# A change to a kernel

A Trainium2 kernel in raw Bass. Each change is traced through the code before it is run; then its result is given, and at the end why.

## The inputs

From the reference program:

~~~python
kernel_name = 'mk_vit_tower_d1_tok_img256_r4_304ad4'
~~~

The reference program's inputs, by name, type and shape:

~~~text
x: float32 [4, 64, 64, 64]
L0_tok_conv1_w: float32 [16, 64]
L0_tok_conv1_b: float32 [16]
L0_tok_bn_gamma: float32 [16]
L0_tok_bn_beta: float32 [16]
L0_tok_bn_mean: float32 [16]
L0_tok_bn_var: float32 [16]
L0_tok_conv2_w: float32 [9, 16]
L0_tok_conv2_b: float32 [9]
L0_attn_Wq: float32 [64, 64]
L0_attn_bq: float32 [64]
L0_attn_Wk: float32 [64, 64]
L0_attn_bk: float32 [64]
L0_attn_Wv: float32 [64, 64]
L0_attn_bv: float32 [64]
L0_ffn_router_w: float32 [32, 64]
L0_ffn_router_b: float32 [32]
L0_ffn_W1: float32 [32, 64, 16]
L0_ffn_b1: float32 [32, 16]
L0_ffn_W2: float32 [32, 16, 64]
L0_ffn_b2: float32 [32, 64]
~~~

## The kernel

This version passes the check below. Parts that the changes do not touch are left out, as marked.

~~~python
import numpy as np
import concourse.bass as bass
from concourse import mybir
from contextlib import ExitStack
F32 = mybir.dt.float32
BF16 = mybir.dt.bfloat16
I32 = mybir.dt.int32
ALU = mybir.AluOpType
ACT = mybir.ActivationFunctionType
AX_X = mybir.AxisListType.X
ds = bass.ds
B, C, IMG, W = 4, 64, 64, 64
O, TAPS = 16, 9
D = W
HH = 2
TILES = IMG // HH
S = TILES * 128
QB = 1024
BT = QB // 128
NQ = S // QB
BLOCKS = B * NQ
PAIRS = TILES // 2
E, H = 32, 16
FT = E * H // 128
RING = 4
GRING = NQ + 1
HRING = NQ + 2
SCALE = float(D) ** -0.5
EPS = 1e-5
BIG = 2.0 ** 100
RSQRT_SEED = float(0x5F3759DF)
SAFE_SCORE = 60.0
BIAS_AT = 4
DB = D + 1
GUARD_STEPS = 4
SAFE_VALUE = SAFE_SCORE / (SCALE * (D + BIAS_AT ** 2))
ONCE = dict(w2c=TAPS * 128, wqm=128, wqb=128, wkm=128, wkb=128,
            w1m=E * H, w1b=E * H, mask=E * H, rm=E, rb=E, wvm=130, wvb=130)
KEPT = dict(w1c=128, bn=5, b2c=TAPS, ident=128, w2=FT * D, b2=D, desc=E, e0=128)
def columns(parts):
    at, out = 0, {}
    for name, n in parts.items():
        out[name] = (at, at + n)
        at += n
    return out, at
ONCE_AT, ONCE_N = columns(ONCE)
KEPT_AT, KEPT_N = columns(KEPT)
NONE = ("sum", "ln", "pow", "aw", "z")
CHOSEN_BY_DMA = range(3, BLOCKS - 2)
USUAL, FIRST_TAP, TAP_PLACES = 0, 1, 6
AT_THE_END = {f"{name}@{BLOCKS - 2}": k for name, k in (("hid0", 7), ("hid1", 8), ("hid2", 7), ("hid3", 8), ("o2", 9))}
AT_THE_END |= {f"{name}@{BLOCKS - 1}": k for name, k in (("hid1", 7), ("hid2", 8), ("o2", 9))}
PLACES = 10
CHUNK = 3
CHUNKS = TAPS // CHUNK
SLOTS = 2
PAIRED = range(1, BLOCKS, 2)
def at(i, names):
    return [f"{n}@{i}" for n in names.split()] if 0 <= i < BLOCKS else []
HALF = PAIRS // 2
def attention(n, g):
    if n > 1:
        return n, g
    return g // HALF, n * HALF + g % HALF
ASKED = PAIRS // NQ - 1
def begins(n, g):
    return g == 0 or n < 2 and g == HALF
def ends(n, g):
    return g == PAIRS - 1 or n < 2 and g == HALF - 1
def opening_groups():
    first = "tap0 tap1 tap2 tap3 tap4 tap5"
    return {
        -1: [*at(0, "c1 " + first), *at(1, "cc cv"), *at(0, "tap6 tap7 tap8 pow0 aw pow1 pow2"), *at(3, "cc"),
             *at(0, "pow3 pow4 pow5"), *at(3, "cv"), *at(0, "xt g")],
        0: at(1, "sum0 sum1 sum2 ln"),
        3: at(1, "xt"),
        4: [*at(1, "g"), *at(2, "sum0 sum1 sum2 ln")],
        HALF: at(3, "sum0 sum1 sum2 ln"),
        10: at(2, "xt"),
        11: at(2, "g"),
# ... lines 81 to 85 left out
def merged(*plans):
    return {g: [f for p in plans for f in p.get(g, [])] for g in range(-1, PAIRS + 1)}
def second_groups():
    return {0: at(4, "sum0 sum1 sum2 ln"), 4: [*at(4, "xt"), *at(5, "sum0 sum1 sum2 ln")],
            5: at(4, "g"), 6: at(7, "cc"), 7: at(7, "cv"), HALF: at(0, "z"), 9: at(5, "xt"), 10: at(5, "g"), 11: at(0, "pz"),
            13: at(6, "sum0 sum1"), 15: at(0, "yt")}
def third_groups():
    return {-1: at(1, "z"), 0: at(0, "lg"), 2: at(0, "ot"), 3: at(1, "pz"), 4: [*at(0, "hid0"), *at(6, "sum2 ln")],
            5: at(0, "hid1"), 6: at(0, "hid2"), 7: at(0, "hid3"), 8: at(1, "yt"), 9: at(0, "o2"), 10: at(1, "lg"),
            11: at(6, "xt"), 12: at(6, "g"), 13: [*at(1, "ot"), *at(7, "sum0 sum1")], 14: at(0, "fin"),
            15: at(1, "hid0"), 16: at(1, "hid1")}
def fourth_groups():
    return {-1: at(2, "z"), 0: at(1, "hid2"), 1: at(1, "hid3"), 2: at(2, "pz"), 3: at(1, "o2"), 4: [*at(9, "cc"), *at(7, "sum2 ln")],
            5: at(2, "yt"), 6: at(2, "lg"), 7: at(1, "fin"), 8: at(7, "xt"), 9: at(7, "g"),
            10: [*at(2, "ot"), *at(8, "sum0 sum1")], 11: at(2, "hid0"), 12: at(2, "hid1"), 13: at(2, "hid2"),
            14: at(2, "hid3"), 15: at(2, "o2"), 16: at(9, "cv")}
def usual_groups(n):
    m, i, j = n - 1, n + NQ, n + NQ + 1
    pair = {4: at(j + 1, "cc"), 7: at(j + 1, "cv")} if j + 1 in PAIRED else {}
    groups = merged({-1: at(m, "z"), 1: at(m - 1, "fin"), 2: at(m, "pz"), 4: at(i, "sum2"), 5: at(m, "yt"),
                     6: at(m, "lg"), 7: at(i, "ln")}, pair,
                    {8: at(m, "ot"), 9: at(i, "xt"), 10: [*at(i, "g"), *at(j, "sum0 sum1")]})
    if m in CHOSEN_BY_DMA:
        return merged(groups, {12: at(m, "hid0"), 13: at(m, "hid1"), 14: at(m, "hid2"), 15: at(m, "hid3"), 16: at(m, "o2")})
    return groups
def last_groups():
    m = BLOCKS - 1
    return merged({-1: at(m, "z"), 2: at(m, "pz"), 3: at(m - 1, "hid0 hid1 hid2 hid3 o2"), 5: at(m, "yt"), 6: at(m, "lg"),
                   7: at(m - 1, "fin"), 8: at(m, "ot"), 9: at(m, "hid0 hid1 hid2 hid3"), 15: at(m, "o2"),
                   16: at(m, "fin")})
def whole_plan():
    return [opening_groups(), second_groups(), third_groups(), fourth_groups(),
            *(usual_groups(n) for n in range(4, BLOCKS)), last_groups()]
def split(fill):
    name, i = fill.split("@")
    return name, int(i)
# ... lines 122 to 137 left out
def vit_block_kernel(nc, x, once, kept, out):
    filters = nc.dram_tensor("filters", (BLOCKS, HH, TAPS, BT * W), F32).ap()
    choices = nc.dram_tensor("choices", (BLOCKS, E, 2, 512), BF16).ap()
    plan = whole_plan()
    places = Places(plan)
    with ExitStack() as ctx:
        def sb(name, shape, dt=F32):
            return ctx.enter_context(nc.sbuf_tensor(name, shape, dt))
        def sem(name):
            return ctx.enter_context(nc.semaphore(name))
        xin = sb("xin", [128, 2, TILES + 2, W])
# ... lines 149 to 172 left out
        stat = sb("stat", [128, 8, BT])
        ones = sb("ones", [128, 128])
        ident_bf = sb("ident_bf", [128, 128], BF16)
        centred_qk = sb("centred_qk", [64, 2, DB])
        row_mean = sb("row_mean", [64, 2])
        power = sb("power", [DB, 2, DB])
        first_scale = sb("first_scale", [128, 1])
        flag = sb("flag", [128, 1], I32)
        g_tile = sb("g_tile", [128, 2, 128])
        max4 = sb("max4", [128, 2, 4])
        neg_max = sb("neg_max", [128, TILES])
        w = sb("w", [128, KEPT_N])
        conv1_w = sb("conv1_w", [128, 64])
        conv2_w = sb("conv2_w", [128, 64])
        w1 = sb("w1", [128, E * H])
# ... lines 188 to 193 left out
        wqk = sb("wqk", [64, 2, 128])
# ... lines 195 to 203 left out
        scores = ctx.enter_context(nc.psum_tensor("scores", [128, 2, QB], F32))
        z_ps = ctx.enter_context(nc.psum_tensor("z_ps", [128, 2, 512], F32))
        both = ctx.enter_context(nc.psum_tensor("both", [128, 2, 512], F32))
# ... lines 207 to 209 left out
        kept_loaded, once_loaded, once_rest_loaded = sem("kept_loaded"), sem("once_loaded"), sem("once_rest_loaded")
        kept_first_loaded, qk_loaded = sem("kept_first_loaded"), sem("qk_loaded")
        x_first_loaded = sem("x_first_loaded")
        x_loaded = [sem("x_loaded0"), sem("x_loaded1")]
        qk_weights_ready, a_written, a_ready = sem("qk_weights_ready"), sem("a_written"), sem("a_ready")
        bn_ready, conv_weights_ready = sem("bn_ready"), sem("conv_weights_ready")
        constants_ready, pool_weights_ready = sem("constants_ready"), sem("pool_weights_ready")
        filled = [sem(f"filled{k}") for k in range(PLACES)]
        drained = [sem(f"drained{k}") for k in range(PLACES)]
        scores_ready, probs_ready, pv_done = sem("scores_ready"), sem("probs_ready"), sem("pv_done")
        scores_ready_again, probs_ready_again = sem("scores_ready_again"), sem("probs_ready_again")
        pv_done_again = sem("pv_done_again")
        z_copied = sem("z_copied")
# ... lines 223 to 231 left out
        centred_ready, power_written, power_read = sem("centred_ready"), sem("power_written"), sem("power_read")
        flag_ready, first_scale_ready = sem("flag_ready"), sem("first_scale_ready")
# ... lines 234 to 238 left out
        def groups_of(n):
            return [(g, plan[n].get(g, [])) for g in range(-1, PAIRS + 1)]
        def blocks_with(i):
            return [k for k in (i, i + 1) if k < BLOCKS]
        def filters_stored_with(i):
            return 16 * HH * min(i + i % 2, BLOCKS - 1)
        def slot_of(i, part):
            nth = (i - 1) * CHUNKS + part
            return nth % SLOTS, nth // SLOTS
        def half_of(c):
            return slice(256 * c, 256 * c + 256)
        def g_copies(i):
            return g_copied[i % GRING], 32 * ((i - NQ) // GRING + 1)
        def rows_of(r):
            return slice(64 * r, 64 * r + 64)
        @block.sync
        def _(sp):
            def load_image(b, lo, hi, loaded):
                for half in range(HH):
                    r0, r1 = max(lo, 1 - half), min(hi, TILES + 2 - half)
                    i0 = half * TILES + r0 - 1
                    sp.dma_start(xin[half * C:(half + 1) * C, b % 2, r0:r1, :],
                                 x[b, :, i0:i0 + r1 - r0, :]).then_inc(loaded, 16)
            def store_block(m):
                fin = f"fin@{m}"
                sp.wait_ge(drained[places.of[fin]], places.nth[fin])
                for half in range(HH):
                    rows = out.rearrange("b (c h q t) w -> b q h c (t w)", c=C, h=HH, q=NQ)
                    sp.dma_start(rows[m // NQ, m % NQ, half, :, :],
                                 out_sb[half * C:(half + 1) * C, m % 2, :, :].rearrange("c t w -> c (t w)")
                                 ).then_inc(out_stored[m % 2], 16)
            def store_filters(i):
                cv = f"cv@{i}"
                sp.wait_ge(drained[places.of[cv]], places.nth[cv])
                for k in blocks_with(i):
                    for half in range(HH):
                        sp.dma_start(filters[k, half, :, :], filters_sb[half * 64:half * 64 + TAPS, half ^ (k - i), :]
                                     ).then_inc(filters_stored, 16)
            def spread_choices(i):
                ot = f"ot@{i}"
                sp.wait_ge(drained[places.of[ot]], places.nth[ot])
                for c in range(2):
                    sp.dma_start(choices[i, :, c, :], onehot_t[64 * c:64 * c + E, :]).then_inc(choices_stored, 16)
                sp.wait_ge(choices_stored, 32 * (i - CHOSEN_BY_DMA[0] + 1))
                for f in range(FT):
                    rows = choices[i, f * 128 // H:(f + 1) * 128 // H, :, :].rearrange("e c n -> e (c n)")
# ... lines 285 to 287 left out
            def spread_filters(i, parts=range(CHUNKS)):
                sp.wait_ge(filters_stored, filters_stored_with(i))
                for part in parts:
                    slot, before = slot_of(i, part)
                    if before:
                        sp.wait_ge(filters_used[slot], before)
                    for half in range(HH):
                        rows = filters[i, half, part * CHUNK:(part + 1) * CHUNK, :]
# ... lines 296 to 298 left out
            def copy_queries(i):
                g = f"g@{i}"
                sp.wait_ge(drained[places.of[g]], places.nth[g])
                for c in range(2):
                    part = g_t[:, i % GRING, :, half_of(c)]
                    sp.dma_start(part[rows_of(1 - c)], part[rows_of(c)]).then_inc(g_copied[i % GRING], 16)
            def load_next_image(n):
                sp.wait_ge(xn_ready, NQ * (n // NQ + 1))
                load_image(n // NQ + 2, 0, TILES + 2, x_loaded[n // NQ % 2])
            first, taps, rest_of_it = KEPT_AT["b2c"][1], ONCE_AT["w2c"][1], ONCE_AT["wkb"][1]
            sp.dma_start(w[:, 0:first], kept[:, 0:first]).then_inc(kept_first_loaded, 16)
            load_image(0, 0, BT + 2, x_first_loaded)
            sp.dma_start(staged[:, 0:taps], once[:, 0:taps]).then_inc(once_loaded, 16)
            sp.dma_start(staged[0:D, taps:rest_of_it], once[0:D, taps:rest_of_it]).then_inc(qk_loaded, 16)
            load_image(0, BT + 2, TILES + 2, x_loaded[0])
            sp.dma_start(w[:, first:], kept[:, first:]).then_inc(kept_loaded, 16)
            load_image(1, 0, TILES + 2, x_loaded[1])
            sp.dma_start(staged[:, rest_of_it:], once[:, rest_of_it:]).then_inc(once_rest_loaded, 16)
            store_filters(1)
            store_filters(3)
# ... lines 319 to 345 left out
                    store_filters(NQ + 5)
            for k in range(2):
                sp.wait_ge(out_stored[k], 32 * BLOCKS // 2)
        @block.gpsimd
        def _(pool):
            P = nc.gpsimd
            P.memset(keys[:, :, :, 0:1], 1.0)
            P.memset(y_block[:, :, 0:1], 1.0)
            P.memset(ones[:, :], 1.0)
            P.memset(conv1_w[:, :], 0.0)
            P.memset(conv2_w[:, :], 0.0)
            pool.drain()
            P.engine_nop().then_inc(constants_ready, 1)
            pool.wait_ge(kept_first_loaded, 16)
            for r in range(2):
                P.tensor_copy(conv1_w[rows_of(r), 0:O], keep["w1c"][rows_of(r), r * O:(r + 1) * O])
            pool.wait_ge(once_loaded, 16)
            for r in range(2):
                P.tensor_copy(conv2_w[64 * r:64 * r + O, 0:TAPS],
                              load["w2c"][64 * r:64 * r + O].rearrange("p (t c) -> p t c", c=128)[:, :, 0])
            pool.drain()
            P.engine_nop().then_inc(conv_weights_ready, 1)
            P.memset(mask_w[:, :], 0.0)
            P.memset(b2_parts[:, :, :], 0.0)
            pool.drain()
            pool.wait_ge(qk_loaded, 16)
            P.tensor_tensor(wqk[:, 0, :], load["wqm"][0:64], load["wqb"][0:64], ALU.subtract)
            P.tensor_tensor(wqk[:, 1, :], load["wkm"][0:64], load["wkb"][0:64], ALU.subtract)
            pool.drain()
            P.tensor_scalar(centred_qk[:, :, D], wqk[:, :, 0], 1.0 / BIAS_AT, None,
                            ALU.mult).then_inc(qk_weights_ready, 1)
            pool.wait_ge(kept_loaded, 16)
            P.tensor_copy(ident_bf[:, :], ident)
            pool.drain()
            P.tensor_copy(b2_bf[:, 0, :], keep["b2"][0:E, :])
            pool.drain()
            P.tensor_tensor(b2_rest[:, 0, :], keep["b2"][0:E, :], b2_bf[:, 0, :], ALU.subtract)
            pool.drain()
            P.tensor_copy(b2_bf[:, 1, :], b2_rest[:, 0, :])
            pool.drain()
            P.tensor_tensor(b2_rest[:, 1, :], b2_rest[:, 0, :], b2_bf[:, 1, :], ALU.subtract)
            pool.drain()
            P.tensor_copy(b2_bf[:, 2, :], b2_rest[:, 1, :])
            pool.drain()
            for r in range(2):
                P.tensor_copy(b2_parts[64 * r:64 * r + E, 0, :], b2_bf[:, 0, :])
                pool.drain()
                P.tensor_copy(b2_parts[64 * r + E:64 * r + 2 * E, 0, :], b2_bf[:, 1, :])
                pool.drain()
                P.tensor_copy(b2_parts[64 * r:64 * r + E, 1, :], b2_bf[:, 2, :])
                pool.drain()
            pool.wait_ge(once_rest_loaded, 16)
            P.tensor_tensor(wv_w[:, :], load["wvm"], load["wvb"], ALU.subtract)
            P.tensor_tensor(router_w[:, :], load["rm"], load["rb"], ALU.subtract)
            P.tensor_tensor(w1[:, :], load["w1m"], load["w1b"], ALU.subtract)
            for r in range(2):
                P.tensor_copy(mask_w[64 * r:64 * r + E, :], load["mask"][0:E])
                pool.drain()
            P.engine_nop().then_inc(pool_weights_ready, 1)
        @block.tensor
        def _(pe):
            T = nc.tensor
            def wait_free(fill):
                if places.earlier[fill]:
                    wait_drained(places.earlier[fill])
            def wait_drained(fill):
                pe.wait_ge(drained[places.of[fill]], places.nth[fill])
            def power_step(k):
                if k == 0:
                    pe.wait_ge(centred_ready, 1)
                    wait_drained("tap4@0")
                    T.matmul(z_ps[0:DB, 0, 0:DB], centred_qk[:, 0, :], centred_qk[:, 1, :], start=True,
                             stop=True).then_inc(power_written, 1)
                else:
                    pe.wait_ge(power_read, k)
                    before = power[:, (k - 1) % 2, :]
                    rows, lhs = (128, ones[0:DB, :]) if k > GUARD_STEPS else (DB, before)
                    T.matmul(z_ps[0:rows, 0, k % 2 * DB:(k % 2 + 1) * DB], lhs, before, start=True,
                             stop=True).then_inc(power_written, 1)
            def turn(tiles, ident=ident):
                for j in range(BT // 2):
                    for h in range(2):
                        for a in range(2):
                            last = T.matmul(both[rows_of(a), h, j * 64:(j + 1) * 64], tiles[2 * j + a][rows_of(h)],
                                            ident[rows_of(h), rows_of(h)], start=True, stop=True)
                return last
            def fill(full):
# ... lines 433 to 435 left out
                elif name == "aw":
                    wait_drained("tap5@0")
                    T.matmul(z_ps[:, 1, 0:128], wqk[:, 0, :], wqk[:, 1, :], start=True,
                             stop=True).then_inc(a_written, 1)
                if name.startswith(NONE):
                    return
# ... lines 442 to 445 left out
                if name == "c1":
                    pe.wait_ge(x_first_loaded, 32)
                    T.matmul(mine[:, 0, :], keep["w1c"], xin[:, 0, 1:BT + 1, :], start=True, stop=True).then_inc(done, 1)
                elif name.startswith("tap"):
                    t = int(name[3:])
# ... lines 451 to 454 left out
                    T.matmul(mine, load["w2c"][rows, t * 128:(t + 1) * 128], conv1_first[rows, :], start=True,
                             stop=True).then_inc(done, 1)
                elif name == "cc":
                    if i == 1:
# ... lines 459 to 560 left out
            def score(n, g, c):
                i, k = attention(n, g)
                for r in range(2):
                    for h in range(2):
                        last = T.matmul(scores[rows_of(h), c, r * 512:(r + 1) * 512],
                                        keys_t[rows_of(r), i // NQ % 2, k * 128 + 64 * h:k * 128 + 64 * h + 64],
                                        g_t[rows_of(r), i % GRING, c, :], start=True, stop=True)
                return last
            def into_z(n, g):
                i, k = attention(n, g)
                for r in range(2):
                    for h in range(2):
                        for c in range(2):
                            last = T.matmul(z_ps[rows_of(c), h, :], keys[rows_of(h), i // NQ % 2, 2 * k + r, :],
                                            probs[rows_of(h), (2 * g + c) % RING, r * 512:(r + 1) * 512],
                                            start=(begins(n, g) and r == 0), stop=(ends(n, g) and r == 1))
                return last
            def usual_score(n, g):
                for c in range(2):
                    unit = (n * PAIRS + g) * 2 + c
                    if unit > 1:
                        pe.wait_ge(probs_ready, unit - 1)
                    score(n, g, c).then_inc(scores_ready, 1)
            def usual_weigh(n, g):
                if begins(n, g) and (n or g):
                    if n < 2:
                        pe.wait_ge(z_kept, 2 * n + g // HALF)
                    else:
                        pe.wait_ge(z_copied, n)
                pe.wait_ge(probs_ready, (n * PAIRS + g) * 2 + 2)
                into_z(n, g).then_inc(pv_done, 1)
# ... lines 592 to 607 left out
            def find_max(b):
# ... lines 609 to 619 left out
                def shift(q):
                    for r in range(2):
                        pe.wait_ge(diag_ready, (q + NQ * b) * 2 + (r + 1))
                        if q + b:
                            pe.wait_ge(shifted_copied, (q + NQ * b) * 2 + (r - 1))
                        T.matmul(both[:, r, :], a_w[rows_of(r), :],
                                 keys_t[rows_of(r), b % 2, q * 512:(q + 1) * 512], start=True, stop=False)
                        T.matmul(both[:, r, :], keep["e0"], diag[:, r, :, :].rearrange("p j n -> p (j n)"),
                                 start=False, stop=True).then_inc(shifted_ready, 1)
                for k, count in enumerate(places.before_block[max(1, NQ * b)]):
                    if count:
                        pe.wait_ge(drained[k], count)
                pe.wait_ge(probs_ready, max(2 * PAIRS * NQ * b, 2 * ASKED + 2))
                tile(0)
                with pe.Fori(1, TILES // 2) as r:
# ... lines 635 to 639 left out
            def shift_if_needed(b):
                pe.wait_ge(flag_ready, 1)
                with pe.If(pe.value_load(flag[0:1, 0:1], min_val=0, max_val=1)):
                    if b == 0:
# ... lines 644 to 660 left out
            def group(n, g, names):
                if n < BLOCKS and 0 <= g < PAIRS:
                    i, k = attention(n, g)
                    if n < 2 and i == 0 and k % (PAIRS // NQ) == 0:
                        wait_drained(f"xt@{k // (PAIRS // NQ)}")
                    if k == 0:
                        wait_drained(f"g@{i}")
                        if i >= NQ:
                            pe.wait_ge(*g_copies(i))
                    if n == 0 and g == 0:
                        pe.wait_ge(flag_ready, 1)
                    usual_score(n, g)
                if g == 0 and n:
                    usual_weigh(n - 1, PAIRS - 1)
                at_once = n < 2 and g == HALF
                if at_once:
                    usual_weigh(n, g - 1)
                for full in names:
                    fill(full)
                if n < BLOCKS and 0 < g < PAIRS and not at_once:
                    usual_weigh(n, g - 1)
            pe.wait_ge(kept_first_loaded, 16)
            for n in range(BLOCKS + 1):
                b = n // NQ
                if n % NQ == 0 and 0 < b < B:
                    wait_drained(f"xt@{n + NQ - 1}")
                    wait_drained(f"g@{n + NQ - 1}")
                    for k in range(n, n + NQ):
# ... lines 689 to 698 left out
        def _(act):
            A = nc.scalar
            MINE = ("c1", "cc", "cv", "xt", "yt", "g", "lg", "ot", "hid")
            def keep_part(n, g):
                if begins(n, g) and 0 < n * PAIRS + g < 2 * PAIRS:
                    act.wait_ge(pv_done, n * PAIRS + g)
                    A.copy(z_part[:, 2 * n + g // HALF - 1, :, :], z_ps[:, :, :]).then_inc(z_kept, 1)
            def drain(full):
                name, i = split(full)
                if name.startswith("pow") and int(name[3:]) <= GUARD_STEPS:
                    k = int(name[3:])
                    act.wait_ge(power_written, k + 1)
                    A.activation(power[:, k % 2, :], z_ps[0:DB, 0, k % 2 * DB:(k % 2 + 1) * DB],
                                 ACT.Square if k == GUARD_STEPS else ACT.Copy,
                                 scale=1.0 if k else 1.0 / SAFE_VALUE).then_inc(power_read, 1)
                elif name == "aw":
                    act.wait_ge(a_written, 1)
                    A.copy(a_w[:, :], z_ps[:, 1, 0:128]).then_inc(a_ready, 1)
                if name == "o2" and i >= BLOCKS - 2:
                    k = places.of[full]
                    act.wait_ge(filled[k], places.nth[full])
                    A.copy(o2_sb[:, :], place[k][:, 0, :]).then_inc(lower_copied, 1)
                if name.startswith(NONE) or not name.startswith(MINE):
                    return
                if name.startswith("hid") and i in CHOSEN_BY_DMA:
                    return
                k = places.of[full]
                mine, done = place[k], drained[k]
                turned = both[:, :, 0:BT // 2 * 64].rearrange("p h (j n) -> p h j n", n=64)
                def in_order(cols):
                    return cols.rearrange("p (j h n) -> p h j n", h=2, n=64)
                act.wait_ge(filled[k], places.nth[full])
                if name == "c1":
                    A.activation(conv1_first[:, :], mine[:, 0, :], ACT.Relu, bias=bn[:, 1:2],
                                 scale=bn[:, 0:1]).then_inc(done, 1)
                elif name == "cc":
                    A.activation(conv1[:, :, :], both[:, :, :], ACT.Relu, bias=bn[:, 1:2],
                                 scale=bn[:, 0:1]).then_inc(done, 1)
                elif name == "cv":
                    if i > 1:
                        act.wait_ge(filters_stored, filters_stored_with(i - 1))
                    A.copy(filters_sb[:, :, :], both[:, :, :]).then_inc(done, 1)
                elif name == "xt":
                    A.copy(in_order(keys_t[:, i // NQ % 2, i % NQ * 512:(i % NQ + 1) * 512]), turned).then_inc(done, 1)
                elif name == "yt":
                    A.copy(in_order(y_t[:, :]), turned).then_inc(done, 1)
                elif name == "g" and i < NQ:
                    A.copy(g_t[:, i % GRING, :, :], both[:, :, :]).then_inc(done, 1)
                elif name == "g":
                    for c in range(2):
                        last = A.copy(g_t[rows_of(c), i % GRING, :, half_of(c)], both[rows_of(c), :, 0:256])
                    last.then_inc(done, 1)
                elif name == "lg":
                    A.copy(logits[:, :, :].rearrange("p (j r) e -> p r j e", r=2),
                           both[:, :, 0:BT // 2 * E].rearrange("p r (j e) -> p r j e", e=E)).then_inc(done, 1)
                elif name == "ot":
                    A.copy(in_order(onehot_t[:, :]), turned).then_inc(done, 1)
                else:
                    mine_of = slice(0, 1 if i == BLOCKS - 1 else 2)
                    A.activation(hidden[:, int(name[3:]), mine_of, :], mine[:, mine_of, :], ACT.Relu).then_inc(done, 1)
            def exponentiate(n, g):
                for c in range(2):
                    unit = (n * PAIRS + g) * 2 + c
                    act.wait_ge(scores_ready, unit + 1)
                    if unit >= RING:
                        act.wait_ge(pv_done, (unit - RING) // 2 + 1)
                    A.activation(probs[:, unit % RING, :], scores[:, c, :], ACT.Exp,
                                 scale=first_scale[:, 0:1] if n == 0 and g <= ASKED else SCALE).then_inc(probs_ready, 1)
                keep_part(n, g)
            def exponentiate_again(g, c):
                unit = 2 * g + c
                act.wait_ge(scores_ready_again, unit + 1)
                if unit >= RING:
                    act.wait_ge(pv_done_again, (unit - RING) // 2 + 1)
                A.activation(probs[:, unit % RING, :], scores[:, c, :], ACT.Exp,
                             scale=SCALE).then_inc(probs_ready_again, 1)
            def find_max(b):
                def tile(r, t):
                    for u in range(2):
                        if t or u:
                            if not (b == 0 and t == 0 and u == 1):
                                act.wait_ge(max_scores_ready, (r + 16 * b) * 8 + (4 * u - 4))
                        A.copy(g_tile[:, u, :], tiles_of_g(b, r, u)).then_inc(g_tile_ready, 1)
                def tiles_of_g(b, r, u):
                    flat = g_t[:, :, u, :].rearrange("p k n -> p k n")
                    return flat[:, (r // (BT // 2) + NQ * b) % GRING, (r % (BT // 2)) * 128:(r % (BT // 2)) * 128 + 128]
                act.drain()
                if b:
                    for k in range(NQ * b, NQ * b + NQ):
                        act.wait_ge(*g_copies(k))
                for r in range(TILES // 2):
                    tile(r, r)
                for q in range(NQ):
                    for r in range(2):
                        act.wait_ge(shifted_ready, (q + NQ * b) * 2 + (r + 1))
                        A.copy(g_t[:, (NQ * b + q) % GRING, r, :], both[:, r, :]).then_inc(shifted_copied, 1)
                act.drain()
            def shift_if_needed(b):
                act.wait_ge(flag_ready, 1)
                with act.If(act.value_load(flag[0:1, 0:1], min_val=0, max_val=1)):
                    if b == 0:
# ... lines 800 to 804 left out
                    if b == 0:
                        for g in range(ASKED + 1):
                            for c in range(2):
                                exponentiate_again(g, c)
                        act.wait_ge(pv_done_again, ASKED + 1)
                        for g in range(ASKED + 1, PAIRS):
                            exponentiate(0, g)
# ... lines 812 to 820 left out
            def group(n, g, names):
                if n < BLOCKS and 0 <= g < PAIRS:
                    if n == 0 and g == 0:
                        act.wait_ge(first_scale_ready, 1)
                    exponentiate(n, g)
                for full in names:
                    drain(full)
            act.wait_ge(constants_ready, 1)
            A.activation(table_loaded[:, :], ones[0:1, 0:1], ACT.Relu)
            act.wait_ge(bn_ready, 1)
            for n in range(BLOCKS + 1):
                if n % NQ == 0 and 0 < n // NQ < B:
                    shift_if_needed(n // NQ)
                for g, names in groups_of(n):
# ... lines 835 to 840 left out
        def _(dve):
            V = nc.vector
            MINE = ("tap", "pz", "o2", "fin")
            def settle():
                dve.drain()
            def wide(v, n):
                return v.unsqueeze(v.ndim).broadcast_to([*v.shape, n])
            def rsqrt(dst, v, half):
                V.tensor_scalar(half.bitcast(I32), v.bitcast(I32), 1, None, ALU.logical_shift_right)
                settle()
                V.tensor_scalar(dst.bitcast(I32), half.bitcast(I32), -1.0, RSQRT_SEED, ALU.mult, ALU.add)
                settle()
                for _ in range(3):
                    V.scalar_tensor_tensor(half, dst, -0.5, dst, ALU.mult, ALU.mult)
                    settle()
                    V.tensor_tensor(half, half, v, ALU.mult)
                    settle()
                    V.scalar_tensor_tensor(dst, half, 1.5, dst, ALU.add, ALU.mult)
                    settle()
            total, var, scratch, rstd = (stat[:, k, :] for k in range(4))
            def normalise(src):
                V.reduce_sum(total, src, AX_X)
                settle()
                V.scalar_tensor_tensor(centred[:, :, :], wide(total, D), -1.0 / D, src, ALU.mult, ALU.add)
                settle()
                V.tensor_tensor(squares[:, :, :], centred[:, :, :], centred[:, :, :], ALU.mult)
                settle()
                V.reduce_sum(total, squares[:, :, :], AX_X)
                settle()
                V.tensor_scalar(var, total, 1.0 / D, EPS, ALU.mult, ALU.add)
                settle()
                rsqrt(rstd, var, scratch)
            def write_normalised(dst):
                return V.tensor_tensor(dst[:, :, 1:D], centred[:, :, 1:D], wide(rstd, D - 1), ALU.mult)
            def residual(i):
                slot = i % HRING
                return hres[:, slot * BT:(slot + 1) * BT, :]
            def layernorm(i):
                settle()
                normalise(residual(i))
                write_normalised(keys[:, i // NQ % 2, i % NQ * BT:(i % NQ + 1) * BT, :]).then_inc(xn_ready, 1)
            def first_best(i):
                dve.wait_ge(drained[places.of[f"lg@{i}"]], places.nth[f"lg@{i}"])
                best = stat[:, 5, :]
                V.reduce_max(best, logits[:, :, :], AX_X)
# ... lines 886 to 903 left out
                product = V.scalar_tensor_tensor(dst, flt, keep["b2c"][:, t:t + 1], pix, ALU.add, ALU.mult)
                if sources_free is not None:
                    product.then_inc(sources_free, 1)
                settle()
                if t:
                    V.tensor_tensor(mine[:, :, lo:hi], mine[:, :, lo:hi], dst, ALU.add)
            def judge():
                norm, safe = stat[:, 6, 0:1], stat[:, 7, 0:1]
                dve.wait_ge(power_written, GUARD_STEPS + 2)
                k = GUARD_STEPS + 1
                V.reduce_sum(norm, z_ps[:, 0, k % 2 * DB:(k % 2 + 1) * DB], AX_X)
                settle()
                V.tensor_scalar(safe, norm, 1.0, None, ALU.is_le)
                settle()
                V.tensor_scalar(first_scale[:, :], safe, SCALE, None, ALU.mult).then_inc(first_scale_ready, 1)
                V.tensor_scalar(flag[:, :], safe, -1.0, 1.0, ALU.mult, ALU.add).then_inc(flag_ready, 1)
            def whole_z(i):
                if i == 0:
                    dve.wait_ge(z_kept, 3)
                    V.tensor_tensor(z_part[:, 0, :, :], z_part[:, 0, :, :], z_part[:, 2, :, :], ALU.add)
                    settle()
                    V.tensor_tensor(z_sb[:, :], z_part[:, 0, 0, :], z_part[:, 0, 1, :], ALU.add).then_inc(z_copied, 1)
                elif i == 1:
                    V.tensor_tensor(z_part[:, 0, 0, :], z_part[:, 1, 0, :], z_part[:, 1, 1, :], ALU.add)
                    settle()
                    dve.wait_ge(pv_done, 2 * PAIRS)
                    V.tensor_tensor(z_sb[:, :], z_part[:, 0, 0, :], z_ps[:, 0, :], ALU.add)
                    settle()
                    V.tensor_tensor(z_sb[:, :], z_sb[:, :], z_ps[:, 1, :], ALU.add).then_inc(z_copied, 1)
                else:
                    dve.wait_ge(pv_done, (i + 1) * PAIRS)
                    V.tensor_copy(z_sb[:, :], z_ps[:, 0, :])
                    settle()
                    V.tensor_tensor(z_sb[:, :], z_sb[:, :], z_ps[:, 1, :], ALU.add).then_inc(z_copied, 1)
            def drain(full):
                name, i = split(full)
                if name == "z":
                    whole_z(i)
                    return
                if name.startswith("pow"):
                    if int(name[3:]) > GUARD_STEPS:
                        judge()
                    return
                if name.startswith("sum"):
                    part = int(name[3:])
                    slot, before = slot_of(i, part)
                    settle()
                    if part == 0:
                        dve.wait_ge(x_loaded[i // NQ % 2], 32 * (i // NQ // 2 + 1))
                    dve.wait_ge(filters_loaded[slot], 32 * (before + 1))
                    for t in range(CHUNK):
                        tap(i, part * CHUNK + t, filter_ring[:, slot, t, :],
# ... lines 956 to 963 left out
                if name.startswith("hid") and i in CHOSEN_BY_DMA:
                    f, k = int(name[3:]), places.of[full]
                    dve.wait_ge(choices_loaded, 16 * FT * (i - CHOSEN_BY_DMA[0] + 1))
                    dve.wait_ge(filled[k], places.nth[full])
                    V.scalar_tensor_tensor(hidden[:, f, :, :], place[k][:, :, :], 0.0, chosen[:, f, :, :], ALU.max,
                                           ALU.mult).then_inc(drained[k], 1)
                    return
                if name.startswith("hid") and i == BLOCKS - 1:
                    f, k = int(name[3:]), places.of[full]
                    dve.wait_ge(filled[k], places.nth[full])
                    V.tensor_scalar(hidden[:, f, 1, :], place[k][:, 1, :], 0.0, None, ALU.max).then_inc(upper_hidden, 1)
                    return
                if not name.startswith(MINE):
                    return
                k = places.of[full]
                mine, done = place[k], drained[k]
                if full == "tap0@0":
                    dve.wait_ge(x_first_loaded, 32)
                if full == "tap6@0":
                    dve.wait_ge(qk_weights_ready, 1)
                    V.reduce_sum(row_mean[:, :], wqk[:, :, 1:D], AX_X)
                    settle()
                    V.tensor_scalar(centred_qk[:, :, 0], row_mean[:, :], -1.0 / D, None, ALU.mult)
                    V.scalar_tensor_tensor(centred_qk[:, :, 1:D], wide(row_mean[:, :], D - 1), -1.0 / D,
                                           wqk[:, :, 1:D], ALU.mult, ALU.add).then_inc(centred_ready, 1)
                dve.wait_ge(filled[k], places.nth[full])
                if name.startswith("tap"):
                    t = int(name[3:])
                    tap(i, t, mine, done)
                    if t == TAPS - 1:
                        layernorm(i)
# ... lines 995 to 1008 left out
                elif name == "o2":
# ... lines 1010 to 1012 left out
                    else:
                        dve.wait_ge(lower_copied, i - (BLOCKS - 3))
                    V.tensor_tensor(o2_sb[:, :], o2_sb[:, :], mine[:, 1, :], ALU.add).then_inc(done, 1)
                else:
                    if i > 1:
                        dve.wait_ge(out_stored[i % 2], 32 * (i // 2))
                    for r in range(2):
                        by_half = [t[:, i % 2].rearrange("p (j r) w -> p j r w", r=2)[:, :, r] for t in (out_sb, h2)]
# ... lines 1021 to 1023 left out
            def find_max(b):
                def tile(r):
                    for u in range(2):
                        for part in range(4):
                            dve.wait_ge(max_scores_ready, (r + 16 * b) * 8 + (4 * u + part + 1))
                            V.reduce_max(max4[:, u, part:part + 1], scores[:, part % 2, :],
                                         AX_X).then_inc(max_scores_read, 1)
                        settle()
                        V.tensor_reduce(neg_max[:, ds(r * 2 + u, 1)], max4[:, u, :], AX_X, ALU.max, negate=True)
                def shift(q):
                    for r in range(2):
                        if q + b:
                            dve.wait_ge(shifted_ready, (q + NQ * b) * 2 + (r - 1))
                        mine = neg_max[:, q * BT:(q + 1) * BT].rearrange("p (j a) -> p j a", a=2)[:, :, r]
                        V.tensor_tensor(diag[:, r, :, :], ident.unsqueeze(1).broadcast_to([128, 4, 128]),
                                        wide(mine, 128), ALU.mult).then_inc(diag_ready, 1)
                with dve.Fori(0, TILES // 2) as r:
                    tile(r)
# ... lines 1042 to 1044 left out
            def shift_if_needed(b):
                dve.wait_ge(flag_ready, 1)
                with dve.If(dve.value_load(flag[0:1, 0:1], min_val=0, max_val=1)):
                    find_max(b)
                with dve.Else():
                    dve.sem_inc(max_scores_read, 4 * TILES)
                    dve.sem_inc(diag_ready, S // 512)
# ... lines 1052 to 1073 left out
def _pack(parts, at, n):
    buf = np.zeros((128, n), np.float32)
    for name, a in parts.items():
        lo, hi = at[name]
        buf[:a.shape[0], lo:hi] = a.reshape(a.shape[0], -1)
    return buf
def _less_row0(w, bias):
    main, base = np.array(w), np.zeros_like(w)
    main[0] = bias
    base[1:] = w[0:1]
    return main, base
def kernel(**inputs):
# ... lines 1086 to 1094 left out
    def twice(m, axis):
        return np.concatenate([m, m], axis)
    def value_diag(m, one):
        v = np.zeros((128, 130), np.float32)
        for k in range(2):
            v[64 * k:64 * k + 64, 65 * k:65 * k + 64] = m
            v[64 * k, 65 * k + 64] = one
        return v
# ... lines 1103 to 1119 left out
    kept = _pack(dict(ident=np.eye(128, dtype=np.float32), w1c=w1c.reshape(128, 128), w2=w2,
                      b2=a["L0_ffn_b2"], desc=np.tile(np.arange(E, 0, -1, dtype=np.float32), (128, 1)),
                      bn=np.tile(bn, (8, 1)), b2c=np.tile(a["L0_tok_conv2_b"][order], (128, 1)), e0=e0),
# ... lines 1123 to 1125 left out
    args = [nc.dram_tensor(n, v.shape, F32, kind="ExternalInput").ap() for n, v in arrays.items()]
    out = nc.dram_tensor("out_dram", (B, S, D), F32, kind="ExternalOutput").ap()
# ... lines 1128 to 1131 left out
~~~

## The check

Each version is built for the chip and then run in the instruction-level simulator with its race detector on. The run must end, and the outputs must be finite and agree with the reference within bounds. A version can fail by a data race, a semaphore race, a deadlock, NaN or inf, wrong values, a read of memory that it has not written, or a refusal by the build. The simulator fills memory that was never written with NaN and refuses most reads of bytes that still belong to an earlier tile. The race detector takes semaphore waits and drains, with what follows from them, as order. Queue order serves between TensorE's matmuls and transposes, except in the row-tile case below; on another engine it does not order a compute instruction's write after an earlier compute instruction's read, whatever the distance. It also counts as data races, when nothing orders them, two engines on one PSUM bank and 32-partition quadrant, reads included; two matmuls from different row tiles of one tiling mode into one bank and quadrant; and two Pool instructions in which different Q7 cores both read or both write the same 16 partitions, the cores being counted from each operand's start partition. A wait on an engine's compute instruction covers its earlier compute instructions. Most reads of SBUF or PSUM bytes last written under another tensor's name are refused, padding included.

## Change 1, to the kernel above

~~~diff
--- before.py
+++ after.py
@@ -51,6 +51,7 @@
 AT_THE_END = {f"{name}@{BLOCKS - 2}": k for name, k in (("hid0", 7), ("hid1", 8), ("hid2", 7), ("hid3", 8), ("o2", 9))}
 AT_THE_END |= {f"{name}@{BLOCKS - 1}": k for name, k in (("hid1", 7), ("hid2", 8), ("o2", 9))}
 PLACES = 10
+WARM_UP = 10
 CHUNK = 3
 CHUNKS = TAPS // CHUNK
 SLOTS = 2
@@ -71,7 +72,7 @@
     first = "tap0 tap1 tap2 tap3 tap4 tap5"
     return {
         -1: [*at(0, "c1 " + first), *at(1, "cc cv"), *at(0, "tap6 tap7 tap8 pow0 aw pow1 pow2"), *at(3, "cc"),
-             *at(0, "pow3 pow4 pow5"), *at(3, "cv"), *at(0, "xt g")],
+             *at(0, "pow3 pow4 pow5 pow6"), *at(3, "cv"), *at(0, "xt g")],
         0: at(1, "sum0 sum1 sum2 ln"),
         3: at(1, "xt"),
         4: [*at(1, "g"), *at(2, "sum0 sum1 sum2 ln")],
@@ -178,6 +179,7 @@
         power = sb("power", [DB, 2, DB])
         first_scale = sb("first_scale", [128, 1])
         flag = sb("flag", [128, 1], I32)
+        norm, judged = sb("norm", [128, 1]), sb("judged", [128, 1])
         g_tile = sb("g_tile", [128, 2, 128])
         max4 = sb("max4", [128, 2, 4])
         neg_max = sb("neg_max", [128, TILES])
@@ -213,6 +215,7 @@
         x_loaded = [sem("x_loaded0"), sem("x_loaded1")]
         qk_weights_ready, a_written, a_ready = sem("qk_weights_ready"), sem("a_written"), sem("a_ready")
         bn_ready, conv_weights_ready = sem("bn_ready"), sem("conv_weights_ready")
+        ones_ready = sem("ones_ready")
         constants_ready, pool_weights_ready = sem("constants_ready"), sem("pool_weights_ready")
         filled = [sem(f"filled{k}") for k in range(PLACES)]
         drained = [sem(f"drained{k}") for k in range(PLACES)]
@@ -249,16 +252,17 @@
             return slice(256 * c, 256 * c + 256)
         def g_copies(i):
             return g_copied[i % GRING], 32 * ((i - NQ) // GRING + 1)
+        def image_rows(b, half, lo, hi):
+            r0, r1 = max(lo, 1 - half), min(hi, TILES + 2 - half)
+            i0 = half * TILES + r0 - 1
+            return xin[half * C:(half + 1) * C, b % 2, r0:r1, :], x[b, :, i0:i0 + r1 - r0, :]
         def rows_of(r):
             return slice(64 * r, 64 * r + 64)
         @block.sync
         def _(sp):
-            def load_image(b, lo, hi, loaded):
-                for half in range(HH):
-                    r0, r1 = max(lo, 1 - half), min(hi, TILES + 2 - half)
-                    i0 = half * TILES + r0 - 1
-                    sp.dma_start(xin[half * C:(half + 1) * C, b % 2, r0:r1, :],
-                                 x[b, :, i0:i0 + r1 - r0, :]).then_inc(loaded, 16)
+            def load_image(b, lo, hi, loaded, halves=range(HH)):
+                for half in halves:
+                    sp.dma_start(*image_rows(b, half, lo, hi)).then_inc(loaded, 16)
             def store_block(m):
                 fin = f"fin@{m}"
                 sp.wait_ge(drained[places.of[fin]], places.nth[fin])
@@ -307,7 +311,7 @@
                 load_image(n // NQ + 2, 0, TILES + 2, x_loaded[n // NQ % 2])
             first, taps, rest_of_it = KEPT_AT["b2c"][1], ONCE_AT["w2c"][1], ONCE_AT["wkb"][1]
             sp.dma_start(w[:, 0:first], kept[:, 0:first]).then_inc(kept_first_loaded, 16)
-            load_image(0, 0, BT + 2, x_first_loaded)
+            load_image(0, 0, BT + 2, x_first_loaded, [0])
             sp.dma_start(staged[:, 0:taps], once[:, 0:taps]).then_inc(once_loaded, 16)
             sp.dma_start(staged[0:D, taps:rest_of_it], once[0:D, taps:rest_of_it]).then_inc(qk_loaded, 16)
             load_image(0, BT + 2, TILES + 2, x_loaded[0])
@@ -349,9 +353,9 @@
         @block.gpsimd
         def _(pool):
             P = nc.gpsimd
+            P.memset(ones[:, :], 1.0).then_inc(ones_ready, 1)
             P.memset(keys[:, :, :, 0:1], 1.0)
             P.memset(y_block[:, :, 0:1], 1.0)
-            P.memset(ones[:, :], 1.0)
             P.memset(conv1_w[:, :], 0.0)
             P.memset(conv2_w[:, :], 0.0)
             pool.drain()
@@ -374,6 +378,20 @@
             pool.drain()
             P.tensor_scalar(centred_qk[:, :, D], wqk[:, :, 0], 1.0 / BIAS_AT, None,
                             ALU.mult).then_inc(qk_weights_ready, 1)
+            part = g_tile[0:64, :, 0:32]
+            P.tensor_tensor(part[:, :, 0:31], wqk[:, :, 1:32], wqk[:, :, 32:63], ALU.add)
+            P.tensor_copy(part[:, :, 31:32], wqk[:, :, 63:64])
+            pool.drain()
+            for n in (16, 8, 4, 2):
+                P.tensor_tensor(part[:, :, 0:n], part[:, :, 0:n], part[:, :, n:2 * n], ALU.add)
+                pool.drain()
+            P.tensor_tensor(row_mean[:, :], part[:, :, 0], part[:, :, 1], ALU.add)
+            pool.drain()
+            P.tensor_scalar(centred_qk[:, :, 0], row_mean[:, :], -1.0 / D, None, ALU.mult)
+            P.tensor_scalar(row_mean[:, :], row_mean[:, :], 1.0 / D, None, ALU.mult)
+            pool.drain()
+            P.tensor_tensor(centred_qk[:, :, 1:D], wqk[:, :, 1:D], row_mean[:, :].unsqueeze(2).broadcast_to([64, 2, D - 1]),
+                            ALU.subtract).then_inc(centred_ready, 1)
             pool.wait_ge(kept_loaded, 16)
             P.tensor_copy(ident_bf[:, :], ident)
             pool.drain()
@@ -402,6 +420,11 @@
                 P.tensor_copy(mask_w[64 * r:64 * r + E, :], load["mask"][0:E])
                 pool.drain()
             P.engine_nop().then_inc(pool_weights_ready, 1)
+            pool.wait_ge(power_read, GUARD_STEPS + 3)
+            P.tensor_scalar(judged[:, :], norm[:, :], 1.0, None, ALU.is_le)
+            pool.drain()
+            P.tensor_scalar(first_scale[:, :], judged[:, :], SCALE, None, ALU.mult).then_inc(first_scale_ready, 1)
+            P.tensor_scalar(flag[:, :], judged[:, :], -1.0, 1.0, ALU.mult, ALU.add).then_inc(flag_ready, 1)
         @block.tensor
         def _(pe):
             T = nc.tensor
@@ -419,9 +442,14 @@
                 else:
                     pe.wait_ge(power_read, k)
                     before = power[:, (k - 1) % 2, :]
-                    rows, lhs = (128, ones[0:DB, :]) if k > GUARD_STEPS else (DB, before)
-                    T.matmul(z_ps[0:rows, 0, k % 2 * DB:(k % 2 + 1) * DB], lhs, before, start=True,
-                             stop=True).then_inc(power_written, 1)
+                    to = z_ps[:, 0, k % 2 * DB:(k % 2 + 1) * DB]
+                    if k <= GUARD_STEPS:
+                        written = T.matmul(to[0:DB], before, before, start=True, stop=True)
+                    elif k == GUARD_STEPS + 1:
+                        written = T.matmul(to[0:DB, 0:1], before, ones[0:DB, 0:1], start=True, stop=True)
+                    else:
+                        written = T.matmul(to[:, 0:1], ones[0:DB, :], before[:, 0:1], start=True, stop=True)
+                    written.then_inc(power_written, 1)
             def turn(tiles, ident=ident):
                 for j in range(BT // 2):
                     for h in range(2):
@@ -679,6 +707,9 @@
                     fill(full)
                 if n < BLOCKS and 0 < g < PAIRS and not at_once:
                     usual_weigh(n, g - 1)
+            pe.wait_ge(ones_ready, 1)
+            for _ in range(WARM_UP):
+                T.matmul(both[:, 0, 0:128], ones[:, :], ones[:, :], start=True, stop=True)
             pe.wait_ge(kept_first_loaded, 16)
             for n in range(BLOCKS + 1):
                 b = n // NQ
@@ -705,10 +736,14 @@
                     A.copy(z_part[:, 2 * n + g // HALF - 1, :, :], z_ps[:, :, :]).then_inc(z_kept, 1)
             def drain(full):
                 name, i = split(full)
-                if name.startswith("pow") and int(name[3:]) <= GUARD_STEPS:
+                if name.startswith("pow"):
                     k = int(name[3:])
+                    cols = DB if k <= GUARD_STEPS else 1
                     act.wait_ge(power_written, k + 1)
-                    A.activation(power[:, k % 2, :], z_ps[0:DB, 0, k % 2 * DB:(k % 2 + 1) * DB],
+                    if k > GUARD_STEPS + 1:
+                        A.copy(norm[:, :], z_ps[:, 0, k % 2 * DB:k % 2 * DB + 1]).then_inc(power_read, 1)
+                        return
+                    A.activation(power[:, k % 2, 0:cols], z_ps[0:DB, 0, k % 2 * DB:k % 2 * DB + cols],
                                  ACT.Square if k == GUARD_STEPS else ACT.Copy,
                                  scale=1.0 if k else 1.0 / SAFE_VALUE).then_inc(power_read, 1)
                 elif name == "aw":
@@ -825,6 +860,7 @@
                     exponentiate(n, g)
                 for full in names:
                     drain(full)
+            act.dma_start(*image_rows(0, 1, 0, BT + 2)).then_inc(x_first_loaded, 16)
             act.wait_ge(constants_ready, 1)
             A.activation(table_loaded[:, :], ones[0:1, 0:1], ACT.Relu)
             act.wait_ge(bn_ready, 1)
@@ -846,17 +882,22 @@
             def wide(v, n):
                 return v.unsqueeze(v.ndim).broadcast_to([*v.shape, n])
             def rsqrt(dst, v, half):
-                V.tensor_scalar(half.bitcast(I32), v.bitcast(I32), 1, None, ALU.logical_shift_right)
-                settle()
-                V.tensor_scalar(dst.bitcast(I32), half.bitcast(I32), -1.0, RSQRT_SEED, ALU.mult, ALU.add)
-                settle()
-                for _ in range(3):
-                    V.scalar_tensor_tensor(half, dst, -0.5, dst, ALU.mult, ALU.mult)
-                    settle()
-                    V.tensor_tensor(half, half, v, ALU.mult)
-                    settle()
-                    V.scalar_tensor_tensor(dst, half, 1.5, dst, ALU.add, ALU.mult)
-                    settle()
+                V.tensor_scalar(dst.bitcast(I32), v.bitcast(I32), -0.5, RSQRT_SEED, ALU.mult, ALU.add)
+                settle()
+                V.tensor_tensor(half, dst, dst, ALU.mult)
+                settle()
+                V.tensor_tensor(half, half, v, ALU.mult)
+                settle()
+                V.scalar_tensor_tensor(half, half, -10.0 / 3.0, half, ALU.add, ALU.mult)
+                settle()
+                V.scalar_tensor_tensor(dst, half, 5.0, dst, ALU.add, ALU.mult)
+                settle()
+                V.scalar_tensor_tensor(half, dst, -27.0 / 1024.0, dst, ALU.mult, ALU.mult)
+                settle()
+                V.tensor_tensor(half, half, v, ALU.mult)
+                settle()
+                V.scalar_tensor_tensor(dst, half, 9.0 / 16.0, dst, ALU.add, ALU.mult)
+                settle()
             total, var, scratch, rstd = (stat[:, k, :] for k in range(4))
             def normalise(src):
                 V.reduce_sum(total, src, AX_X)
@@ -907,16 +948,6 @@
                 settle()
                 if t:
                     V.tensor_tensor(mine[:, :, lo:hi], mine[:, :, lo:hi], dst, ALU.add)
-            def judge():
-                norm, safe = stat[:, 6, 0:1], stat[:, 7, 0:1]
-                dve.wait_ge(power_written, GUARD_STEPS + 2)
-                k = GUARD_STEPS + 1
-                V.reduce_sum(norm, z_ps[:, 0, k % 2 * DB:(k % 2 + 1) * DB], AX_X)
-                settle()
-                V.tensor_scalar(safe, norm, 1.0, None, ALU.is_le)
-                settle()
-                V.tensor_scalar(first_scale[:, :], safe, SCALE, None, ALU.mult).then_inc(first_scale_ready, 1)
-                V.tensor_scalar(flag[:, :], safe, -1.0, 1.0, ALU.mult, ALU.add).then_inc(flag_ready, 1)
             def whole_z(i):
                 if i == 0:
                     dve.wait_ge(z_kept, 3)
@@ -941,8 +972,6 @@
                     whole_z(i)
                     return
                 if name.startswith("pow"):
-                    if int(name[3:]) > GUARD_STEPS:
-                        judge()
                     return
                 if name.startswith("sum"):
                     part = int(name[3:])
@@ -979,13 +1008,6 @@
                 mine, done = place[k], drained[k]
                 if full == "tap0@0":
                     dve.wait_ge(x_first_loaded, 32)
-                if full == "tap6@0":
-                    dve.wait_ge(qk_weights_ready, 1)
-                    V.reduce_sum(row_mean[:, :], wqk[:, :, 1:D], AX_X)
-                    settle()
-                    V.tensor_scalar(centred_qk[:, :, 0], row_mean[:, :], -1.0 / D, None, ALU.mult)
-                    V.scalar_tensor_tensor(centred_qk[:, :, 1:D], wide(row_mean[:, :], D - 1), -1.0 / D,
-                                           wqk[:, :, 1:D], ALU.mult, ALU.add).then_inc(centred_ready, 1)
                 dve.wait_ge(filled[k], places.nth[full])
                 if name.startswith("tap"):
                     t = int(name[3:])
~~~

### Trace

1. The diff in order.
- `WARM_UP = 10`, and `pow6` joins group -1.
- New SBUF `norm` and `judged`; new semaphore `ones_ready`.
- `image_rows` is factored out. The sync queue loads half 0 of the first rows and the activation queue loads half 1, both on `x_first_loaded`.
- Pool writes `ones` first. It takes over the `row_mean`/`centred_qk` work with scratch in `g_tile`, and also the judgement that writes `first_scale` and `flag`.
- PE: `power_step` has three forms for k > 0, and ten warm-up matmuls write `both[:, 0, 0:128]`.
- ACT: `pow5` copies one column, and `pow6` copies into `norm`.
- DVE: new `rsqrt`; `judge` and the `tap6@0` block are removed.

2. First-row load. Does the count still reach its waits? Half 0 adds 16 from sync and half 1 adds 16 from ACT. PE and DVE wait for 32, the total of both, so neither wait can be met by one transfer alone. For half 0, rows 1..BT+1 of `xin` are written; for half 1, rows 0..BT+1. These are the old slices. A DMA from the ACT queue is legal, and it precedes ACT's first wait. Closed.

3. Warm-up. PE waits `ones_ready` 1, which sits on the memset of `ones` itself, so the 128x128 operand is written. The output is 128 fp32 columns in bank 0 of `both`, with full 128-row tiles, and no other engine has a printed access to that bank before a `filled` wait. Later PE writes follow in TensorE order. `start=True` on each leaves no accumulation owed. Closed by the later readers' `wait_ge(filled[k], ...)`.

4. Pool sum, by hand. `part[0:31]` = columns 1..31 plus columns 32..62, and `part[31]` = column 63, so all 63 columns are in 32 values. Passes n = 16, 8, 4, 2 each end in a drain and leave two values; `row_mean` is their sum, followed by a drain. The second operand `n:2n` never overlaps the written `0:n`. All operands start at partition 0, so the Q7 cores own the same partitions throughout. The values are right.

5. Next lines on Pool:
`P.tensor_scalar(centred_qk[:, :, 0], row_mean[:, :], -1.0 / D, ...)`
`P.tensor_scalar(row_mean[:, :], row_mean[:, :], 1.0 / D, ...)`
`pool.drain()`
The first reads `row_mean` on partitions 0..63, both columns. The second overwrites the same bytes. Is there a drain or wait between them? The drain before the pair orders the write of the sum ahead of both; the drain after the pair orders the scaled value ahead of the subtraction. Between the two there is nothing: no `pool.drain()`, no `then_inc`, no `wait_ge`. Queue order on Pool does not order a write after an earlier read in this check. The cores would in fact start in order on their own partitions, but the detector does not take that as order. The pair is an unordered read and write of the same SBUF bytes on every schedule, since both lie on an unconditional path.

6. Does something make the pair harmless, such as different buffers? `row_mean` is one `[64, 2]` tensor, named identically in both. The in-place operand of the second instruction is its own read and write and raises nothing; the earlier instruction's read is the problem. The finding stands.

7. Remaining Pool accesses. `centred_qk` columns 0, 1:D and D are disjoint, and `centred_ready` on the last covers the earlier ones. `part` in `g_tile` meets ACT's `g_tile` copies only inside `find_max`, behind `flag_ready`, which Pool raises later. Closed.

8. Power steps. For k = 5, lhsT is `power[:, 0, :]` [65, 65] and rhs is `ones[0:65, 0:1]`, writing 65 partitions at column 65. ACT copies one column to `power[:, 1, 0:1]` after `power_written` 6. PE's k = 4 read of that slot is covered by that count. For k = 6, K = 65, M = 128, N = 1, into column 0, after `power_read` 6; ACT's k = 4 read of that region is covered. ACT writes `norm` and `power_read` reaches 7 = `GUARD_STEPS + 3`, the value Pool awaits. The `fill` lines that dispatch `pow` are left out; the printed `power_step` handles k = 6.

9. Judgement. `norm` is full 128 partitions, so `judged`, `first_scale` and `flag` are written everywhere. A drain separates `judged` from its readers. `first_scale` and `flag` both only read `judged`. PE waits `flag_ready` before the first score, so its later writes to `z_ps` follow ACT's `norm` read through `power_read`. No cycle: Pool waits on loads and on `power_read`, and PE's and ACT's power steps need `centred_ready`, the earlier taps and the other work ahead of them in group -1, none of which waits for Pool's judgement.

10. `rsqrt`. Seed = bits times -0.5 plus the magic constant, in fp32 arithmetic, whose rounding of the bits is far smaller than the seed error. With h = y*y*v near 1, the factor is h*h - 10h/3 + 5, equal to 8/3 at h = 1, which is 8/3 of the third-order step. Then y1*y1*v = 64/9, times -27/1024 gives -3/16; plus 9/16 gives 3/8, and 3/8 * 8/3 = 1. Every line is followed by `settle()`. Closed.

11. Removed DVE block. Its `qk_weights_ready` wait guarded reads of `wqk` and writes of `centred_qk`, which now run on Pool after its own drain. `dve.wait_ge(power_written, ...)` went with the DVE read of `z_ps`. Nothing printed still depends on either.

12. Weighing: arithmetic, counts and PSUM order hold. The one fault is the missing order between the read of `row_mean` for column 0 and its in-place rescaling, met in the opening on every schedule. The forecast is a data race reported on `row_mean`, although the values would probably be right.

Verdict before the run: it fails with a data race (chance of passing: 5 in 100).

### Result

The version passed the check.

## Why change 1 passed

A near version was refused by the build:

~~~text
ValueError: I-515 (InstTensorScalarPtr): ins[0], tensor 'z_ps', is in PSUM, which the Pool engine (nc.gpsimd) cannot read or write, and the compiler refuses it. Issue this instruction on nc.vector or nc.scalar, or give it a tensor in SBUF
  line 1147, in kernel: vit_block_kernel(nc, *args, out)
  line 353, in vit_block_kernel: @block.gpsimd
  line 424, in _: P.tensor_scalar(judged[:, :], z_ps[:, 0, 0:1], 1.0, None, ALU.is_le)
~~~

From that version to this one:

~~~diff
--- before.py
+++ after.py
@@ -180,5 +180,5 @@
         first_scale = sb("first_scale", [128, 1])
         flag = sb("flag", [128, 1], I32)
-        judged = sb("judged", [128, 1])
+        norm, judged = sb("norm", [128, 1]), sb("judged", [128, 1])
         g_tile = sb("g_tile", [128, 2, 128])
         max4 = sb("max4", [128, 2, 4])
@@ -421,6 +421,6 @@
                 pool.drain()
             P.engine_nop().then_inc(pool_weights_ready, 1)
-            pool.wait_ge(power_written, GUARD_STEPS + 3)
-            P.tensor_scalar(judged[:, :], z_ps[:, 0, 0:1], 1.0, None, ALU.is_le)
+            pool.wait_ge(power_read, GUARD_STEPS + 3)
+            P.tensor_scalar(judged[:, :], norm[:, :], 1.0, None, ALU.is_le)
             pool.drain()
             P.tensor_scalar(first_scale[:, :], judged[:, :], SCALE, None, ALU.mult).then_inc(first_scale_ready, 1)
@@ -737,8 +737,11 @@
             def drain(full):
                 name, i = split(full)
-                if name.startswith("pow") and int(name[3:]) <= GUARD_STEPS + 1:
+                if name.startswith("pow"):
                     k = int(name[3:])
                     cols = DB if k <= GUARD_STEPS else 1
                     act.wait_ge(power_written, k + 1)
+                    if k > GUARD_STEPS + 1:
+                        A.copy(norm[:, :], z_ps[:, 0, k % 2 * DB:k % 2 * DB + 1]).then_inc(power_read, 1)
+                        return
                     A.activation(power[:, k % 2, 0:cols], z_ps[0:DB, 0, k % 2 * DB:k % 2 * DB + cols],
                                  ACT.Square if k == GUARD_STEPS else ACT.Copy,
~~~

The new guard result must reach Pool, which the Trainium skill's PSUM page says cannot touch PSUM. The final matmul writes `z_ps`; ACT moves it with `A.copy(norm[:, :], ...)` and increments `power_read`. Pool then reads the SBUF tensor `norm` after `pool.wait_ge(power_read, GUARD_STEPS + 3)`. With `GUARD_STEPS = 4` that is 7, exactly the increments of `pow0` to `pow6`. The near version read `z_ps[:, 0, 0:1]` in the same `tensor_scalar` on Pool, and the build named `ins[0]` and refused it. The rule comes from the message and the skill alike.

The place that looked weakest is `row_mean`: one `tensor_scalar` reads it and the next rescales it in place, with no drain between. The run reported no race. Both instructions start at partition 0 on 64 partitions, so each Q7 core handles the same share of both, and the skill's GPSIMD page says a core starts the next instruction when its share of the last is finished. That likely makes the pair safe on the chip. Why the detector stays silent is not shown; the stated check does not grant queue order here.

The trace in hindsight. Step 5 went wrong: it quoted the two `row_mean` instructions and took the unordered pair "on every schedule" for a certain report. It did note that the cores "would in fact start in order on their own partitions", which the check does not take as order, and then treated the missing order as a certain report for this Pool pair. The passing result contradicts that certainty. Step 6 repeated the finding, and step 12's forecast rests on it alone. The printed start partitions and the skill's per-core account suggest that the pair is harmless on the chip; they do not by themselves explain the detector's silence.

Step 8 counted `power_read` correctly to 7, but neither it nor step 9 asked why ACT must carry the value to `norm`: the engine legality that the near version broke was not visited. The recounts in steps 4, 8 and 10 hold: 63 columns, the two-slot reuse, and 3/8 times 8/3 equal to 1.

To carry over. When a judgement moves to Pool, check that each operand is in SBUF and that the awaited count covers the copy out of PSUM. For two Pool instructions over the same bytes, at least one writing them, put a drain or a wait between them whatever their start partitions and core shares; a run that reports nothing, as here, does not show the pair ordered.
